# A change to a kernel

A Trainium2 kernel in raw Bass. Each change is traced through the code before it is run; then its result is given, and at the end why.

## The inputs

From the reference program:

~~~python
kernel_name = 'mk_adaln_d1_jaxref_r4_19ba95'
~~~

The reference program's inputs, by name, type and shape:

~~~text
L0_attn_u: float32 [2, 2048, 512]
L0_attn_W_in: float32 [2320, 512]
L0_attn_W_conv: float32 [1280, 1, 4]
L0_attn_b_conv: float32 [1280]
L0_attn_dt_bias: float32 [16]
L0_attn_A_log: float32 [16]
L0_attn_Dp: float32 [16]
L0_attn_norm_w: float32 [1024]
L0_attn_W_out: float32 [512, 1024]
L0_ffn_wq_gate: int32 [1408, 512]
L0_ffn_s_gate: float32 [1408]
L0_ffn_wq_up: int32 [1408, 512]
L0_ffn_s_up: float32 [1408]
L0_ffn_wq_down: int32 [512, 1408]
L0_ffn_s_down: float32 [512]
L0_c: float32 [2, 512]
L0_wmod: float32 [512, 3072]
~~~

## The kernel

This version passes the check below. Parts that the changes do not touch are left out, as marked.

~~~python
from contextlib import ExitStack
import concourse.bass as bass
from concourse import mybir
F32 = mybir.dt.float32
FR = mybir.dt.float32r
I32 = mybir.dt.int32
ALU = mybir.AluOpType
ACT = mybir.ActivationFunctionType
AX_X = mybir.AxisListType.X
P = 128
# ... lines 11 to 17 stand in the diff
    return n - 1
def after(n):
    return n + 1
def wait(eng, sem, n, per, c):
    v = count(n, per, c)
    if v > 0:
        eng.wait_ge(sem, v)
# ... lines 25 to 28 left out
def spread_gate(nc, dve, out, cols, done):
    nc.vector.tensor_copy(out, cols.unsqueeze(2).broadcast_to([P, out.shape[1], P])).then_inc(done, 1)
class Setup:
    ROWS = 3
    def __init__(self, nc, T, A, sem):
        self.nc, self.T, self.A = nc, T, A
        KD = T.D // P
        Z, X0 = T.DI - T.ZQ, T.DI + T.H
        self.c_in, self.param_in, self.row_in, self.wout_in = (
            sem(s) for s in ("c_in", "param_in", "row_in", "wout_in"))
        self.mod_in = [[sem(f"mod_in{s}_{half}") for half in range(2)] for s in range(6)]
        self.silu_c_done, self.mod_done, self.mod_read, self.cols_done, self.cols_read = (
            sem(s) for s in ("silu_c_done", "mod_done", "mod_read", "cols_done", "cols_read"))
# ... lines 42 to 44 left out
        self.win_high, self.win_low, self.const_step = sem("win_high"), sem("win_low"), sem("const_step")
# ... lines 46 to 65 left out
        T, A = self.T, self.A
# ... lines 67 to 76 left out
    def sync(self, sp, load_x):
        nc, T, A = self.nc, self.T, self.A
        KH = T.DI // P // 2
# ... lines 80 to 107 left out
    def gpsimd(self, pool, rstd):
        nc, T, A = self.nc, self.T, self.A
        step = self.const_step
        nc.gpsimd.memset(A.ident[:], 0.0).then_inc(step, 1)
        nc.gpsimd.memset(A.triu[:], 1.0).then_inc(step, 1)
        nc.gpsimd.memset(T.neg_half[:], -0.5).then_inc(step, 1)
        nc.gpsimd.memset(A.ones[:], 1.0).then_inc(step, 1)
        pool.wait_ge(step, 4)
        nc.gpsimd.affine_select(out=A.ident[:], in_=A.ident[:], compare_op=ALU.not_equal, fill=1.0,
# ... lines 117 to 123 stand in the diff
        pool.wait_ge(self.win_low, 2)
        nc.gpsimd.memset(A.raw[:, :, 0:3], 0.0).then_inc(step, 1)
        for b in range(2):
            pool.wait_ge(self.win_low, 4 + b)
            nc.gpsimd.memset(A.S[b][:], 0.0).then_inc(step, 1)
# ... lines 129 to 134 left out
        A = self.A
# ... lines 136 to 145 left out
        nc, A = self.nc, self.A
# ... lines 147 to 162 left out
        A = self.A
# ... lines 164 to 167 left out
    def wout_scale(self, act):
        A, KH = self.A, len(self.wo_stage)
# ... lines 170 to 174 left out
        A = self.A
# ... lines 176 to 181 left out
        nc, T, A = self.nc, self.T, self.A
# ... lines 183 to 198 left out
        nc, A = self.nc, self.A
# ... lines 200 to 223 left out
        T, A = self.T, self.A
# ... lines 225 to 235 left out
    def section(self, pe, s):
        KD = self.T.D // P
# ... lines 238 to 246 left out
        A = self.A
# ... lines 248 to 257 left out
        T, A = self.T, self.A
# ... lines 259 to 266 left out
        A = self.A
# ... lines 268 to 274 left out
def mixer_stage(nc, T, A, ff, ctx):
    D, DI, H, HD = T.D, T.DI, T.H, T.HD
    KD, KI = D // P, DI // P
    KH = KI // 2
    MX = T.CD // P
    SC, NC = T.SC, T.SC // P
    N = 2 * T.S // SC
    HH = H // 2
    W = HH * HD
    SP_STEPS = 17
    T_USES, A_USES = 12, 18
    X0 = DI + H
    ZQ = T.ZQ
    Z = DI - ZQ
# ... lines 289 to 295 stand in the diff
    a_filled, a_emptied = sem("a_filled"), sem("a_emptied")
    t_filled, t_emptied = sem("t_filled"), sem("t_emptied")
# ... lines 298 to 305 stand in the diff
    rstd_step, XD_done, y_summed, gate_z, gated, rs_step, out_step = (
        sem(s) for s in ("rstd_step", "XD_done", "y_summed", "gate_z", "gated", "rs_step", "out_step"))
# ... lines 308 to 324 left out
    def a_wait(eng, sem_, n, key, back):
        r, off = a_slot(n, key)
        wait(eng, sem_, n, A_USES, off + r + back)
        return accs[r % 2] if n != N else state
# ... lines 329 to 347 left out
    NWQ = T.wq.shape[0] // P
    EXTRA = (6, 11)
    assert NWQ == 2 * N + 1
    def wq_chunk(n, s):
        return 2 * n + s + sum(n >= e for e in EXTRA)
# ... lines 353 to 359 left out
    def _(sp):
# ... lines 361 to 370 left out
                    .then_inc(x_in[c], 16)
        def prologue():
# ... lines 373 to 379 stand in the diff
            q = wq_chunk(n, s)
            wait(sp, widened, q, 1, 1)
            sp.dma_start(wq_rows(T.wf, q), A.wst[:]).then_inc(wq_out, 16)
# ... lines 383 to 439 left out
    def _(pool):
# ... lines 441 to 477 left out
        def turn(n, b):
            u = before(n)
            own, bef, nxt = has_own(n), has_before(n), has_next(n)
# ... lines 481 to 493 left out
    def _(act):
        def evac_ln(n, b, turn_n):
            for j in range(2):
# ... lines 497 to 499 left out
                for q in range(2):
                    k = 2 * j + q
                    last = nc.scalar.activation(h32[:, k, :], ps[:, q * SC:(q + 1) * SC], ACT.Identity,
                                                bias=T.modc[:, 2 * (n == N), k, b:b + 1],
                                                scale=T.modc[:, 2 * (n == N) + 1, k, b:b + 1])
                last.then_inc(t_emptied, 1)
        def widen(n, s):
# ... lines 507 to 512 stand in the diff
        def widen_second(n):
            if n != N - 1:
                widen(n, 1)
        def evac_tile(n, b, m):
            ps = a_wait(act, a_filled, n, ("m", m), 1)
            wait(act, tail_step, n, 2, 0)
            wait(act, yoff_done, before(n), 2 * NC, 0)
            nc.scalar.activation(A.raw[:, m, 3:3 + SC], ps[:, 0:SC], ACT.Copy)
# ... lines 521 to 527 stand in the diff
            ps = a_wait(act, a_filled, n, ("z", j), 1)
# ... lines 529 to 531 left out
            nc.scalar.activation(A.siluz[:, c, f * W:e], ps[:, 0:e - f * W], ACT.Silu).then_inc(a_emptied, 1)
        def evac_zdt(n, b, c):
            ps = a_wait(act, a_filled, n, ("zdt", c), 1)
            if c == 0:
                wait(act, gated, before(n), NC, 0)
                wait(act, softplus_step, before(n), SP_STEPS, 0)
            nc.scalar.activation(A.zdt[b][:, c, :], ps[:, 0:ZQ + H], ACT.Copy).then_inc(a_emptied, 1)
        def silu_q(n, b):
            a_wait(act, a_emptied, n, ("zdt", 1), 1)
# ... lines 541 to 589 left out
        def first():
# ... lines 591 to 619 left out
            silu_z(n, 0)
# ... lines 621 to 626 stand in the diff
            silu_tile(n, b, 6)
# ... lines 628 to 637 left out
            exp_decay(n, 0, 0)
# ... lines 639 to 644 stand in the diff
            if bef:
                evac_x(n, u, 0)
            if own:
# ... lines 648 to 652 left out
            if bef:
# ... lines 654 to 659 stand in the diff
            if bef:
                evac_x(n, u, 1)
            if own:
                evac_tile(n, b, 4)
            if bef:
# ... lines 665 to 671 stand in the diff
                evac_tile(n, b, 6)
# ... lines 673 to 675 left out
            if own:
# ... lines 677 to 680 left out
            if bef:
                scale_out(n, u, 0)
            if own:
# ... lines 684 to 689 stand in the diff
            if own:
# ... lines 691 to 698 left out
            if own:
# ... lines 700 to 705 left out
            if own:
# ... lines 707 to 712 stand in the diff
            evac_x(n, u, 0)
# ... lines 714 to 735 left out
    def _(dve):
        def stats(n, c):
            wait(dve, x_in[c], n, 16, 16)
            wait(dve, rstd_step, n, 2 * NC, 2 * c + 2 - 2 * NC)
            wait(dve, normed, before(n), NC, c + 1)
            wait(dve, stats_step, n, 2 * NC, 2 * c + 2 - 2 * NC)
            nc.vector.bn_stats(A.bst[c][:], A.xl[c][:]).then_inc(stats_step, 1)
            wait(dve, stats_step, n, 2 * NC, 2 * c + 1)
            nc.vector.bn_aggr(A.mv[c][:], A.bst[c][:]).then_inc(stats_step, 1)
        def norm(n, turn_n, c):
            wait(dve, rstd_step, n, 2 * NC, 2 * c + 2)
            nc.vector.tensor_scalar(A.xl[c][:], A.xl[c][:], A.mv[c][:, 0:1], A.rstd[:, c:c + 1],
                                    ALU.subtract, ALU.mult).then_inc(normed, 1)
        def split_h(n, turn_n, c):
            t_wait(dve, t_emptied, turn_n, ("ln", 1), 1)
            if turn_n != -1:
                a_wait(dve, a_filled, turn_n, ("z", 3), 1)
            wait(dve, split, n, 2 * NC, 2 * c)
            s = slice(c * P, (c + 1) * P)
            h = h32[:, :, s]
            nc.vector.tensor_copy(A.hThi[:, :, s], h).then_inc(split, 1)
# ... lines 757 to 773 stand in the diff
        sp0, sp1, sp2, sp3, sp4, sp5 = A.sp
        def dt_first(n, b):
            a_wait(dve, a_emptied, n, ("zdt", 1), 1)
            wait(dve, softplus_step, n, SP_STEPS, 0)
            nc.vector.tensor_tensor(sp0[:], A.zdt[b][:, :, ZQ:ZQ + H],
                                    A.dtb[:].unsqueeze(1).broadcast_to([P, NC, H]), ALU.add) \
                .then_inc(softplus_step, 1)
# ... lines 781 to 805 stand in the diff
            wait(dve, cs_out, n, 16, 0)
            wait(dve, diff_done, n, 2 * NC, 0)
            nc.vector.tensor_copy(A.s3[:, 0:2 * NC * H], small[:, 0:2 * NC * H]).then_inc(sums_step, 1)
            wait(dve, sums_step, n, 3, 1)
            nc.vector.tensor_tensor(A.s3[:, 2 * NC * H:3 * NC * H], A.s3[:, NC * H:2 * NC * H],
                                    A.s3[:, 0:NC * H], ALU.subtract).then_inc(sums_step, 1)
            nc.vector.tensor_copy(A.csT[:], small[0:NC * H, 2 * P:3 * P]).then_inc(sums_step, 1)
        def diff(u, c, f):
            if f == 0:
                wait(dve, cs_in[c], u, 16, 16)
                wait(dve, sums_step, u, 3, 3)
# ... lines 817 to 820 left out
        def mask_G(u):
            wait(dve, G_done, u, 1, 1)
            wait(dve, M_done, u, 2 * NC, 0)
            nc.vector.tensor_tensor(A.Gm[:], small[:, 0:NC * P].rearrange("p (c l) -> p c l", c=NC),
                                    A.triu[:].unsqueeze(1).broadcast_to([P, NC, P]), ALU.mult).then_inc(G_masked, 1)
# ... lines 826 to 837 left out
        def decay_X(n, u, c):
# ... lines 839 to 843 left out
            nc.vector.tensor_tensor(A.X[:].rearrange("p (h d) -> p h d", h=H),
                                    A.X[:].rearrange("p (h d) -> p h d", h=H),
                                    A.e3[:, o:o + H].unsqueeze(2).broadcast_to([P, H, HD]),
                                    ALU.mult).then_inc(Xdec_done, 1)
        def read_yoff(n, u, b, c, f):
            wait(dve, yoff_done, u, 2 * NC, 2 * c + f + 1)
            if f == 0:
                if c:
                    t_wait(dve, t_filled, n, ("g", 0, 1), 1)
                elif u != 0:
                    t_wait(dve, t_filled, u, ("g", 1, 1), 1)
# ... lines 855 to 861 stand in the diff
                nc.vector.tensor_tensor(heads(A.S[1 - b], f), heads(A.S[1 - b], f), e3(1, c, f),
                                        ALU.mult).then_inc(S_step, 1)
        def read_ydiag(u, c, f):
            wait(dve, ydiag_done, u, 2 * NC, 2 * c + f + 1)
            wait(dve, XD_done, u, NC, c + 1)
            nc.vector.tensor_tensor(A.XD[:, f * W:(f + 1) * W], ydiag[:, 0:W], A.XD[:, f * W:(f + 1) * W],
                                    ALU.add).then_inc(ydiag_read, 1)
        def gate(n, u, b, c):
            wait(dve, yoff_read, u, 2 * NC, 2 * c + 2)
            wait(dve, ydiag_read, u, 2 * NC, 2 * c + 2)
            nc.vector.tensor_tensor(A.yt[:], A.yt[:], A.XD[:], ALU.add).then_inc(y_summed, 1)
            wait(dve, y_summed, u, NC, c + 1)
            a_wait(dve, a_emptied, u, ("z", 2 * c + 1), 1)
            nc.vector.tensor_tensor(A.yt[:, 0:Z], A.yt[:, 0:Z], A.siluz[:, c, :], ALU.mult).then_inc(gate_z, 1)
            wait(dve, siluq_done, u, 1, 1)
            nc.vector.tensor_tensor(A.yt[:, Z:], A.yt[:, Z:], A.zdt[1 - b][:, c, 0:ZQ], ALU.mult).then_inc(gated, 1)
            wait(dve, gate_z, u, NC, c + 1)
        def read_state(u, b, c, f):
# ... lines 880 to 882 left out
            nc.vector.tensor_tensor(s, state[:, 0:W], s, ALU.add).then_inc(S_step, 1)
        def low_g(n, u, c):
            wait(dve, ghi_done, u, NC, c + 1)
            ps = t_wait(dve, t_filled, n, ("g", c, 0), 1)
# ... lines 887 to 907 stand in the diff
            setup.vector(dve, lambda: [stats(0, c) for c in range(NC)], lambda: [norm(0, -1, c) for c in range(NC)],
                         lambda: [split_h(0, -1, c) for c in range(NC)])
        def first():
            n, b = 0, 0
            setup.low(dve, 2)
# ... lines 913 to 941 stand in the diff
            norm(after(n), n, 1)
# ... lines 943 to 946 left out
            split_h(after(n), n, 0)
# ... lines 948 to 954 stand in the diff
            if bef:
                mask_G(u)
                scores(u, 0, 0)
                scores(u, 0, 1)
# ... lines 959 to 984 stand in the diff
                read_yoff(n, u, b, 1, 0)
# ... lines 986 to 1021 stand in the diff
                tails(n, b)
            if nxt:
                split_h(after(n), n, 1)
            if own:
# ... lines 1026 to 1071 left out
    def _(pe):
# ... lines 1073 to 1099 left out
        def project_tile(n, m):
            ps = a_wait(pe, a_emptied, n, ("m", m), -1)
            o = X0 + m * P
            mm = product(ps[:, 0:SC],
                         [(lambda w, a, k=k: Win[w][:, k, o:o + P], lambda w, a, k=k: hT[a][:, k, :])
                          for k in range(KD)], PARTS)
            mm.then_inc(a_filled, 1)
        def project_z(n, j):
            ps = a_wait(pe, a_emptied, n, ("z", j), -1)
            c, f = divmod(j, 2)
            s = slice(c * P, (c + 1) * P)
            o, e = f * W, min((f + 1) * W, Z)
            mm = product(ps[:, 0:e - o],
                         [(lambda w, a, k=k: hT[a][:, k, s], lambda w, a, k=k: Win[w][:, k, o:e])
                          for k in range(KD)], PARTS)
            mm.then_inc(a_filled, 1)
        def scores_G(n, u, b):
            wait(pe, silu_done, u, MX, MX)
            wait(pe, sums_step, n, 3, 0)
# ... lines 1119 to 1123 left out
        def cumulate(n):
            wait(pe, softplus_step, n, SP_STEPS, SP_STEPS)
            wait(pe, G_masked, n, 1, 0)
            a = A.a[:, :, :].rearrange("p c h -> p (c h)")
            nc.tensor.matmul(small[:, 0:NC * H], A.triu[:], a, start=True, stop=True)
            nc.tensor.matmul(small[:, NC * H:2 * NC * H], A.ones[:], a, start=True, stop=True)
            mm = nc.tensor.matmul(small[0:NC * H, 2 * P:3 * P], a, A.triu[:], start=True, stop=True)
# ... lines 1131 to 1137 stand in the diff
            s = slice(c * P, (c + 1) * P)
            for f in range(2):
                wait(pe, silu_done, u, MX, 4 * f + 4)
                ps = t_wait(pe, t_emptied, n, ("x", c, f), -(n != N))
                for q in range(4):
                    mm = nc.tensor.transpose(ps[:, q * P:(q + 1) * P], A.xc[1 - b][:, 4 * f + q, s], A.ident[:])
                mm.then_inc(t_filled, 1)
        def transpose_B(n, u, b, c):
            s = slice(c * P, (c + 1) * P)
            wait(pe, silu_done, u, MX, MX - 1)
            ps = t_wait(pe, t_emptied, n, ("x", c, 2), -(n != N))
            nc.tensor.transpose(ps[:, 0:P], A.xc[1 - b][:, MX - 2, s], A.ident[:]).then_inc(t_filled, 1)
        def y_off(u, b, c, f):
            s = slice(c * P, (c + 1) * P)
            wait(pe, silu_done, u, MX, MX)
            wait(pe, yoff_read, u, 2 * NC, 2 * c + f)
# ... lines 1154 to 1160 stand in the diff
                wait(pe, S_step, before(u), 4 * NC, 0)
            nc.tensor.matmul(yoff[:, 0:W], A.xc[1 - b][:, MX - 1, s], A.S[1 - b][:, f * W:(f + 1) * W],
                             start=True, stop=True).then_inc(yoff_done, 1)
        def y_diag(n, u, c, f):
            wait(pe, M_done, u, 2 * NC, 2 * c + f + 1)
            t_wait(pe, t_emptied, n, ("x", c, f), 1)
            wait(pe, ydiag_read, u, 2 * NC, 2 * c + f)
            for h in range(HH):
                g = f * HH + h
                mm = nc.tensor.matmul(ydiag[:, h * HD:(h + 1) * HD], A.L[c][:, g, :],
                                      A.X[:, g * HD:(g + 1) * HD], start=True, stop=True)
            mm.then_inc(ydiag_done, 1)
        def states(n, u, c, f):
            wait(pe, Xdec_done, u, NC, c + 1)
            t_wait(pe, t_emptied, n, ("x", c, 2), 1)
            if f:
                wait(pe, S_step, u, 4 * NC, 4 * c + 3)
            else:
                wait(pe, S_step, u, 4 * NC, 4 * c)
            nc.tensor.matmul(state[:, 0:W], A.Btok[:], A.X[:, f * W:(f + 1) * W],
                             start=True, stop=True).then_inc(state_done, 1)
        def transpose_g(n, u, c):
            wait(pe, gated, u, NC, c + 1)
            for f in range(2):
                if n != N:
                    ps = t_wait(pe, t_emptied, n, ("g", c, f), -1)
                elif f == 0:
                    ps = t_wait(pe, t_emptied, n, ("g", c, 0), 0)
                else:
                    wait(pe, glo_done, u, NC, c + 1)
                for q in range(4):
                    k = 4 * f + q
                    mm = nc.tensor.transpose(ps[:, q * P:(q + 1) * P], A.yt[:, k * P:(k + 1) * P], A.ident[:])
                mm.then_inc(t_filled, 1)
# ... lines 1195 to 1246 left out
        def turn(n, b):
            u = before(n)
            own, bef, nxt = has_own(n), has_before(n), has_next(n)
            if bef:
                scores_G(n, u, b)
            if own:
                project_zdt(n, 0)
            if bef:
                y_off(u, b, 0, 0)
            if own:
# ... lines 1257 to 1267 stand in the diff
            if bef:
                y_diag(n, u, 0, 1)
            if own:
                project_tile(n, 2)
                project_tile(n, 3)
            if bef:
                states(n, u, 0, 0)
            if own:
# ... lines 1276 to 1290 left out
            if bef:
                y_diag(n, u, 1, 0)
            if own:
                cumulate(n)
                project_tile(n, 8)
            if bef:
                project_out(n, u, 0)
            if own:
                project_tile(n, 9)
            if bef:
                y_off(u, b, 1, 1)
            if own:
                turn_flag(n)
            if bef:
                y_diag(n, u, 1, 1)
            if own:
                project_z(n, 0)
            if bef:
                states(n, u, 1, 0)
            if own:
                project_z(n, 1)
            if bef:
                transpose_g(n, u, 1)
            if own:
                project_z(n, 2)
            if nxt:
                transpose_ln(after(n), n)
            if bef:
                states(n, u, 1, 1)
            if own:
                project_z(n, 3)
            if bef:
                project_out(n, u, 1)
        def drain(project):
# ... lines 1325 to 1327 left out
            wait(pe, split, N, 2 * NC, 2 * NC)
            project(0, 0)
            wait(pe, a_emptied, N, A_USES, -2)
# ... lines 1331 to 1360 left out
class FeedForward:
# ... lines 1362 to 1366 left out
        self.nc, self.T, self.B = nc, T, B
        self.KD, self.KH = T.D // P, T.HID // P
        self.N = len(self.TURNS)
        self.NC = [size // P for _, _, size in self.TURNS]
# ... lines 1371 to 1377 left out
        self.stats_step, self.rstd_step, self.normed, self.split, self.down_read, self.summed = (
            sem(s) for s in ("ff_stats_step", "ff_rstd_step", "ff_normed", "ff_split", "down_read", "summed"))
        self.flag_step, self.flag_turned = sem("flag_step"), sem("flag_turned")
# ... lines 1381 to 1390 left out
    def hidden_tile(self, t, part, m):
        B, KH = self.B, self.KH
# ... lines 1393 to 1399 left out
        T, B = self.T, self.B
# ... lines 1401 to 1415 left out
        B, T = self.B, self.T
# ... lines 1417 to 1430 left out
        nc, B = self.nc, self.B
# ... lines 1432 to 1442 left out
        nc, B = self.nc, self.B
# ... lines 1444 to 1451 left out
        B, q, size = self.B, self.KH * t + m, self.TURNS[t][2]
# ... lines 1453 to 1456 left out
    def evac_ln(self, act, t, tiles):
        T, B, KD = self.T, self.B, self.KD
# ... lines 1459 to 1466 left out
    def scalar(self, act):
        KD = self.KD
# ... lines 1469 to 1477 left out
        nc, B = self.nc, self.B
# ... lines 1479 to 1488 left out
        B = self.B
# ... lines 1490 to 1492 left out
    def split_h(self, dve, t):
        nc, B, KD, size = self.nc, self.B, self.KD, self.TURNS[t][2]
        for k in range(KD):
            wait(dve, self.t_emptied, t - 1, KD, k + 1)
            if k == 0:
                wait(dve, self.up_done, t, self.KH, 0)
                wait(dve, self.split, t - 1, 2 * KD, 0)
            h32, hi, lo = B.h32[:, k, 0:size], self.h(t, 0, k), self.h(t, 1, k)
            nc.vector.tensor_copy(hi, h32).then_inc(self.split, 1)
            wait(dve, self.split, t - 1, 2 * KD, 2 * k + 1)
            nc.vector.tensor_tensor(lo, h32, hi.bitcast(F32), ALU.subtract).then_inc(self.split, 1)
    def hidden(self, dve, t, m):
        nc, B, q, size = self.nc, self.B, self.KH * t + m, self.TURNS[t][2]
# ... lines 1506 to 1513 left out
        nc.vector.scalar_tensor_tensor(hid, self.ups[m % 2][:, 0:size], self.T.sup[:, m:m + 1], B.sg[m % 2][:, 0:size],
                                       ALU.mult, ALU.mult).then_inc(self.hid_step, 1)
# ... lines 1516 to 1519 left out
    def vector_flag(self, dve):
        nc, B = self.nc, self.B
# ... lines 1522 to 1528 stand in the diff
                        self.T.gate2c[:, :, b], self.rows_spread)
    def read_rows(self, dve):
# ... lines 1531 to 1534 left out
        B = self.B
# ... lines 1536 to 1560 left out
        nc, B = self.nc, self.B
# ... lines 1562 to 1568 left out
        nc, B = self.nc, self.B
# ... lines 1570 to 1584 left out
        nc, B, KD, KH = self.nc, self.B, self.KD, self.KH
# ... lines 1586 to 1631 left out
def adaln_block(nc, T):
    T.D, T.DI, T.CD, T.H, T.HD, T.S, T.HID = 512, 1024, 1280, 16, 64, 2048, 1408
    T.NIN = T.DI + T.CD + T.H
    T.SC, T.SC2 = 256, 512
    T.ZQ = 256
    KD, KI, MX, KH = T.D // P, T.DI // P, T.CD // P, T.HID // P
    NC = T.SC // P
    T.x1 = nc.dram_tensor("x1_scratch", [2, T.S, T.D], F32, kind="Internal").ap()
    T.wf = nc.dram_tensor("widened_scratch", list(T.wq.shape), F32, kind="Internal").ap()
    T.cs_d = nc.dram_tensor("sums_scratch", [NC, T.H, P], F32, kind="Internal").ap()
    with ExitStack() as outer:
        def sb(ctx, name, shape, dt=F32):
            return ctx.enter_context(nc.sbuf_tensor(name, shape, dt))
        psum = [outer.enter_context(nc.psum_tensor(f"bank{i}", [P, 512], F32)) for i in range(8)]
        T.modc = sb(outer, "modc", [P, 4, KD, 2])
        T.neg_half = sb(outer, "neg_half", [P, 1])
        T.gate2c, T.wtop = sb(outer, "gate2_cols", [P, KD, 2]), sb(outer, "wtop", [P, 1])
        T.params = sb(outer, "params", [P, MX + KI + 2 * KH + KD])
        T.sgate, T.sup = T.params[:, MX + KI:MX + KI + KH], T.params[:, MX + KI + KH:MX + KI + 2 * KH]
# ... lines 1651 to 1654 left out
        T.gate_row = [sb(outer, f"gate_row{b}", [P, T.D]) for b in range(2)]
        with ExitStack() as ctx:
# ... lines 1657 to 1661 left out
            zdt0 = sb(ctx, "z_dt0", [P, NC, T.ZQ + T.H])
            A.xl = [sb(ctx, f"x_tile{c}", [P, T.D]) for c in range(NC)]
            A.wst = sb(ctx, "wq_rows", [P, 512])
# ... lines 1665 to 1668 left out
            A.wconv, A.bconv = sb(ctx, "wconv", [P, MX, 4]), T.params[:, 0:MX]
# ... lines 1670 to 1676 stand in the diff
            A.bst = [sb(ctx, f"bn_stats{c}", [P, 6]) for c in range(NC)]
            A.mv = [sb(ctx, f"mean_var{c}", [P, 2]) for c in range(NC)]
            A.rstd, A.rs, A.ssq = (sb(ctx, s, [P, NC]) for s in ("rstd", "inv_rms", "square_sum"))
            A.tail = [sb(ctx, f"conv_tail{b}", [P, MX, 3]) for b in range(2)]
            A.xc = [xc0, sb(ctx, "xBC1", [P, MX, T.SC])]
            A.siluz = sb(ctx, "silu_z", [P, NC, T.DI - T.ZQ])
            A.zdt = [zdt0, sb(ctx, "z_dt1", [P, NC, T.ZQ + T.H])]
            A.sp = [sb(ctx, f"softplus{j}", [P, NC, T.H]) for j in range(6)]
# ... lines 1685 to 1721 left out
def kernel(**inputs):
# ... lines 1723 to 1730 left out
        return nc.dram_tensor(name, a.shape, mybir.dt.from_np(a.dtype), kind="ExternalInput").ap()
    T = Tensors()
    T.x = put("x", inputs["L0_attn_u"])
# ... lines 1734 to 1736 left out
    T.winT = put("W_inT", np.concatenate([w_in[:, :di], w_in[:, -h:], w_in[:, di:-h]], axis=1))
    T.woutT = put("W_outT", np.asarray(inputs["L0_attn_W_out"]).T)
    T.wconv = put("W_conv", inputs["L0_attn_W_conv"])
    T.bconv = put("b_conv", inputs["L0_attn_b_conv"])
    T.dtb = put("dt_bias_in", inputs["L0_attn_dt_bias"])
    T.alog = put("A_log", inputs["L0_attn_A_log"])
    T.Dp = put("Dp", inputs["L0_attn_Dp"])
    T.normw = put("norm_w", inputs["L0_attn_norm_w"])
    wq = [np.ascontiguousarray(np.asarray(inputs[f"L0_ffn_wq_{w}"]).T).reshape(-1, 512) for w in ("gate", "up", "down")]
    T.wq = put("wqT", np.concatenate(wq, axis=0))
    T.sgate_in = put("s_gate", inputs["L0_ffn_s_gate"])
    T.sup_in = put("s_up", inputs["L0_ffn_s_up"])
    T.sdown = put("s_down", inputs["L0_ffn_s_down"])
    T.cT = put("cT_in", np.asarray(inputs["L0_c"]).T)
    T.wmod = put("w_mod", inputs["L0_wmod"])
    T.out = nc.dram_tensor("out", inputs["L0_attn_u"].shape, F32, kind="ExternalOutput").ap()
# ... lines 1753 to 1755 left out
~~~

## The check

Each version is built for the chip and then run in the instruction-level simulator with its race detector on. The run must end, and the outputs must be finite and agree with the reference within bounds. A version can fail by a data race, a semaphore race, a deadlock, NaN or inf, wrong values, a read of memory that it has not written, or a refusal by the build. The simulator fills memory that was never written with NaN and refuses most reads of bytes that still belong to an earlier tile. The race detector takes semaphore waits and drains, with what follows from them, as order. Queue order serves between TensorE's matmuls and transposes, except in the row-tile case below; on another engine it does not order a compute instruction's write after an earlier compute instruction's read, whatever the distance. It also counts as data races, when nothing orders them, two engines on one PSUM bank and 32-partition quadrant, reads included; two matmuls from different row tiles of one tiling mode into one bank and quadrant; and two Pool instructions in which different Q7 cores both read or both write the same 16 partitions, the cores being counted from each operand's start partition. A wait on an engine's compute instruction covers its earlier compute instructions. Most reads of SBUF or PSUM bytes last written under another tensor's name are refused, padding included.

## Change 1, to the kernel above

~~~diff
--- before.py
+++ after.py
@@ -11,7 +11,7 @@
 EPS = 1e-5
 FLOOR = 0.25
 ZERO_POINT = 128.0
-EXACT_INT = 4096.0
+EXACT_SQUARE = 4096.0 ** 2
 def count(n, per, c):
     return n * per + c
 def before(n):
@@ -117,7 +117,6 @@
                                 base=0, pattern=[[-1, P]], channel_multiplier=1).then_inc(step, 1)
         nc.gpsimd.affine_select(out=A.triu[:], in_=A.triu[:], compare_op=ALU.is_ge, fill=0.0,
                                 base=0, pattern=[[1, P]], channel_multiplier=-1).then_inc(step, 1)
-        nc.gpsimd.memset(T.wtop[:], 0.0).then_inc(step, 1)
         for b in range(2):
             nc.gpsimd.memset(A.tail[b][:], 0.0).then_inc(step, 1)
         rstd()
@@ -289,7 +288,8 @@
     sem = lambda name: ctx.enter_context(nc.semaphore(name))
     setup = Setup(nc, T, A, sem)
     resid_in, cs_out = sem("resid_in"), sem("cs_out")
-    wq_in, wq_out, widened, measured = (sem(s) for s in ("wq_in", "wq_out", "widened", "measured"))
+    wq_in, wq_out, widened, measured, top_step = (
+        sem(s) for s in ("wq_in", "wq_out", "widened", "measured", "top_step"))
     ghi_done, glo_done = sem("ghi_done"), sem("glo_done")
     x_in, cs_in, x1_out = ([sem(f"{s}{c}") for c in range(NC)] for s in ("x_in", "cs_in", "x1_out"))
     cs_done, G_done = sem("cs_done"), sem("G_done")
@@ -298,8 +298,9 @@
     yoff_done, ydiag_done, state_done = sem("yoff_done"), sem("ydiag_done"), sem("state_done")
     silu_done, siluq_done, e3_done, edt_done, decay_done, sq_done = (
         sem(s) for s in ("silu_done", "siluq_done", "e3_done", "edt_done", "decay_done", "sq_done"))
-    stats_step, normed, split, conv_step, softplus_step, sums_step = (
-        sem(s) for s in ("stats_step", "normed", "split", "conv_step", "softplus_step", "sums_step"))
+    stats_step, normed, split, softplus_step, sums_step = (
+        sem(s) for s in ("stats_step", "normed", "split", "softplus_step", "sums_step"))
+    conv_even, conv_odd = sem("conv_even"), sem("conv_odd")
     tail_step, diff_done, G_masked, M_done, Xdec_done = (
         sem(s) for s in ("tail_step", "diff_done", "G_masked", "M_done", "Xdec_done"))
     yoff_read, ydiag_read, S_step = sem("yoff_read"), sem("ydiag_read"), sem("S_step")
@@ -373,7 +374,7 @@
             setup.sync(sp, lambda: load_x(0, 0))
         def load_wq(n, s):
             q = wq_chunk(n, s)
-            wait(sp, measured, q, 2, 0)
+            wait(sp, measured, q, 1, 0)
             wait(sp, wq_out, q, 16, 0)
             sp.dma_start(A.wst[:].bitcast(I32), wq_rows(T.wq, q)).then_inc(wq_in, 16)
         def store_wq(n, s):
@@ -507,6 +508,16 @@
             wait(act, wq_in, wq_chunk(n, s), 16, 16)
             nc.scalar.activation(A.wst[:], A.wst[:].bitcast(I32), ACT.Copy, bias=-ZERO_POINT) \
                 .then_inc(widened, 1)
+        def measure(n, s):
+            q = wq_chunk(n, s)
+            wait(act, wq_out, q, 16, 16)
+            nc.scalar.activation(A.wst[:], A.wst[:], ACT.Square, accum_out=A.wsq[:, q:q + 1]).then_inc(measured, 1)
+        def measure_extra(n):
+            if n in EXTRA:
+                measure(n, -1)
+        def measure_second(n):
+            if n != N - 1:
+                measure(n, 1)
         def widen_extra(n):
             if n in EXTRA:
                 widen(n, -1)
@@ -521,7 +532,7 @@
             nc.scalar.activation(A.xc[b][:, m, :], ps[:, 0:SC], ACT.Identity, bias=A.bconv[:, m:m + 1],
                                  scale=A.wconv[:, m, 3:4]).then_inc(a_emptied, 1)
         def silu_tile(n, b, m):
-            wait(act, conv_step, n, 3 * MX, 3 * (m + 1))
+            wait(act, (conv_even, conv_odd)[m % 2], n, 3 * MX // 2, 3 * (m // 2 + 1))
             x = A.xc[b][:, m, :]
             nc.scalar.activation(x, x, ACT.Silu).then_inc(silu_done, 1)
         def silu_z(n, j):
@@ -621,6 +632,7 @@
             silu_q(n, b)
             silu_tile(n, b, 4)
             setup.wout_hi(act)
+            measure(n, 0)
             silu_tile(n, b, 5)
             silu_z(n, 1)
             setup.wout_scale(act)
@@ -639,6 +651,7 @@
             exp_decay(n, 0, 1)
             exp_decay(n, 1, 0)
             exp_decay(n, 1, 1)
+            measure_second(n)
         def turn(n, b):
             u = before(n)
             own, bef, nxt = has_own(n), has_before(n), has_next(n)
@@ -654,6 +667,7 @@
                 evac_B(n, u, 0)
             if own:
                 evac_tile(n, b, 2)
+                widen_extra(n)
                 silu_q(n, b)
                 evac_tile(n, b, 3)
                 silu_tile(n, b, 0)
@@ -665,7 +679,7 @@
                 evac_B(n, u, 1)
             if own:
                 evac_tile(n, b, 5)
-                widen_extra(n)
+                measure_extra(n)
                 silu_tile(n, b, 1)
                 silu_tile(n, b, 2)
                 silu_tile(n, b, 3)
@@ -684,6 +698,7 @@
                 evac_tile(n, b, 9)
                 silu_z(n, 0)
                 silu_tile(n, b, 5)
+                measure(n, 0)
             if bef:
                 square(u, 1)
                 evac_g(n, u, 1)
@@ -707,6 +722,7 @@
                 exp_decay(n, 1, 0)
                 exp_sums(n)
                 exp_decay(n, 1, 1)
+                measure_second(n)
         def drain():
             n, u = N, N - 1
             ff.silu_gate(act, 0, 0)
@@ -757,17 +773,19 @@
             wait(dve, split, n, 2 * NC, 2 * c + 1)
             nc.vector.tensor_tensor(A.hTlo[:, :, s], h, A.hThi[:, :, s].bitcast(F32),
                                     ALU.subtract).then_inc(split, 1)
-        def conv(n, b, m):
-            a_wait(dve, a_emptied, n, ("m", m), 1)
-            for j in range(3):
-                if j:
-                    wait(dve, conv_step, n, 3 * MX, 3 * m + j)
-                nc.vector.scalar_tensor_tensor(A.xc[b][:, m, :], A.raw[:, m, j:j + SC], A.wconv[:, m, j:j + 1],
-                                               A.xc[b][:, m, :], ALU.mult, ALU.add).then_inc(conv_step, 1)
+        def conv(n, b, m, j):
+            done, q = (conv_even, conv_odd)[m % 2], 3 * (m // 2) + j
+            if j == 0:
+                a_wait(dve, a_emptied, n, ("m", m), 1)
+            else:
+                wait(dve, done, n, 3 * MX // 2, q)
+            nc.vector.scalar_tensor_tensor(A.xc[b][:, m, :], A.raw[:, m, j:j + SC], A.wconv[:, m, j:j + 1],
+                                           A.xc[b][:, m, :], ALU.mult, ALU.add).then_inc(done, 1)
         def tails(n, b):
             if n == N - 1:
                 return
-            wait(dve, conv_step, n, 3 * MX, 3 * MX)
+            wait(dve, conv_even, n, 3 * MX // 2, 3 * MX // 2)
+            wait(dve, conv_odd, n, 3 * MX // 2, 3 * MX // 2)
             wait(dve, tail_step, n, 2, 0)
             nc.vector.tensor_copy(A.tail[b][:], A.raw[:, :, SC:SC + 3]).then_inc(tail_step, 1)
             nc.vector.tensor_copy(A.raw[:, :, 0:3], A.tail[1 - b][:]).then_inc(tail_step, 1)
@@ -781,25 +799,32 @@
             wait(dve, softplus_step, n, SP_STEPS, 1)
             nc.vector.scalar_tensor_tensor(sp1[:], sp0[:], -1.0, sp0[:], ALU.mult, ALU.min) \
                 .then_inc(softplus_step, 1)
-        def softplus(n):
-            wait(dve, edt_done, n, 1, 1)
-            step = [2]
-            def did(ins):
-                ins.then_inc(softplus_step, 1)
-                step[0] += 1
-                wait(dve, softplus_step, n, SP_STEPS, step[0])
-            did(nc.vector.tensor_scalar(sp2[:], sp1[:], 2.0, None, ALU.add))
-            did(nc.vector.reciprocal(sp2[:], sp2[:]))
-            did(nc.vector.tensor_tensor(sp3[:], sp1[:], sp2[:], ALU.mult))
-            did(nc.vector.tensor_tensor(sp4[:], sp3[:], sp3[:], ALU.mult))
-            did(nc.vector.tensor_scalar(sp5[:], sp4[:], 1.0 / 15.0, None, ALU.mult))
-            for k in (13, 11, 9, 7, 5, 3):
-                did(nc.vector.scalar_tensor_tensor(sp5[:], sp5[:], 1.0 / k, sp4[:], ALU.add, ALU.mult))
-            did(nc.vector.scalar_tensor_tensor(sp5[:], sp5[:], 1.0, sp3[:], ALU.add, ALU.mult))
-            did(nc.vector.tensor_scalar(sp0[:], sp0[:], 0.0, None, ALU.max))
-            did(nc.vector.scalar_tensor_tensor(sp5[:], sp5[:], 2.0, sp0[:], ALU.mult, ALU.add))
-            nc.vector.tensor_tensor(A.a[:], sp5[:], A.negA[:].unsqueeze(1).broadcast_to([P, NC, H]),
-                                    ALU.mult).then_inc(softplus_step, 1)
+        def softplus(n, s):
+            if s == 0:
+                wait(dve, edt_done, n, 1, 1)
+                ins = nc.vector.tensor_scalar(sp2[:], sp1[:], 2.0, None, ALU.add)
+            else:
+                wait(dve, softplus_step, n, SP_STEPS, s + 2)
+            if s == 1:
+                ins = nc.vector.reciprocal(sp2[:], sp2[:])
+            elif s == 2:
+                ins = nc.vector.tensor_tensor(sp3[:], sp1[:], sp2[:], ALU.mult)
+            elif s == 3:
+                ins = nc.vector.tensor_tensor(sp4[:], sp3[:], sp3[:], ALU.mult)
+            elif s == 4:
+                ins = nc.vector.tensor_scalar(sp5[:], sp4[:], 1.0 / 15.0, None, ALU.mult)
+            elif 5 <= s <= 10:
+                ins = nc.vector.scalar_tensor_tensor(sp5[:], sp5[:], 1.0 / (23 - 2 * s), sp4[:], ALU.add, ALU.mult)
+            elif s == 11:
+                ins = nc.vector.scalar_tensor_tensor(sp5[:], sp5[:], 1.0, sp3[:], ALU.add, ALU.mult)
+            elif s == 12:
+                ins = nc.vector.tensor_scalar(sp0[:], sp0[:], 0.0, None, ALU.max)
+            elif s == 13:
+                ins = nc.vector.scalar_tensor_tensor(sp5[:], sp5[:], 2.0, sp0[:], ALU.mult, ALU.add)
+            elif s == 14:
+                ins = nc.vector.tensor_tensor(A.a[:], sp5[:], A.negA[:].unsqueeze(1).broadcast_to([P, NC, H]),
+                                              ALU.mult)
+            ins.then_inc(softplus_step, 1)
         def sums(n):
             wait(dve, cs_done, n, 1, 1)
             wait(dve, e3_done, n, 1, 0)
@@ -855,7 +880,7 @@
                 wait(dve, sq_done, u, NC, c)
                 wait(dve, e3_done, u, 1, 1)
                 if u == 0 and c == 0:
-                    dve.wait_ge(setup.const_step, 12)
+                    dve.wait_ge(setup.const_step, 11)
             nc.vector.tensor_tensor(heads(A.yt, f), yoff[:, 0:W].rearrange("p (h d) -> p h d", h=HH), e3(0, c, f),
                                     ALU.mult).then_inc(yoff_read, 1)
             if u != N - 1 or c == 0:
@@ -887,21 +912,12 @@
             nc.vector.tensor_tensor(A.gTlo[:, :, :].rearrange("p k t -> p (k t)"), ps[:, 0:W],
                                     A.gThi[:, :, :].rearrange("p k t -> p (k t)").bitcast(F32),
                                     ALU.subtract).then_inc(glo_done, 1)
-        def measure(n, s):
-            q = wq_chunk(n, s)
-            wait(dve, widened, q, 1, 1)
-            wait(dve, measured, q, 2, 0)
-            nc.vector.tensor_reduce(A.wm1[:], A.wst[:], AX_X, ALU.max, apply_absolute_value=True) \
-                .then_inc(measured, 1)
-            wait(dve, measured, q, 2, 1)
-            nc.vector.tensor_tensor(T.wtop[:], T.wtop[:], A.wm1[:], ALU.max).then_inc(measured, 1)
-        def measure_extra(n):
-            if n in EXTRA:
-                measure(n, -1)
-        def measure_second(n):
-            if n != N - 1:
-                measure(n, 1)
-            else:
+        def top_square(n):
+            if n == N - 1:
+                wait(dve, measured, NWQ, 1, 0)
+                nc.vector.tensor_reduce(T.wtop[:], A.wsq[:], AX_X, ALU.max).then_inc(top_step, 1)
+        def exact_flag(n):
+            if n == N - 1:
                 ff.vector_flag(dve)
                 ff.vector_spread(dve)
         def prologue():
@@ -913,29 +929,62 @@
             dve.wait_ge(setup.row_in, 16 * setup.ROWS)
             dt_first(n, b)
             setup.low(dve, 3)
-            dve.wait_ge(setup.const_step, 10)
-            conv(n, b, 0)
+            dve.wait_ge(setup.const_step, 9)
+            conv(n, b, 0, 0)
+            conv(n, b, 0, 1)
+            conv(n, b, 0, 2)
             setup.minus_A(dve)
-            conv(n, b, 1)
+            conv(n, b, 1, 0)
+            conv(n, b, 1, 1)
+            conv(n, b, 1, 2)
             setup.gate(dve, 2)
             setup.low(dve, 4)
             setup.low(dve, 5)
-            softplus(n)
-            conv(n, b, 2)
-            conv(n, b, 3)
+            softplus(n, 0)
+            softplus(n, 1)
+            softplus(n, 2)
+            softplus(n, 3)
+            softplus(n, 4)
+            softplus(n, 5)
+            softplus(n, 6)
+            softplus(n, 7)
+            softplus(n, 8)
+            softplus(n, 9)
+            softplus(n, 10)
+            softplus(n, 11)
+            softplus(n, 12)
+            softplus(n, 13)
+            softplus(n, 14)
+            conv(n, b, 2, 0)
+            conv(n, b, 2, 1)
+            conv(n, b, 2, 2)
+            conv(n, b, 3, 0)
+            conv(n, b, 3, 1)
+            conv(n, b, 3, 2)
             setup.vectors(dve, 3)
-            conv(n, b, 4)
-            conv(n, b, 5)
+            conv(n, b, 4, 0)
+            conv(n, b, 4, 1)
+            conv(n, b, 4, 2)
+            conv(n, b, 5, 0)
+            conv(n, b, 5, 1)
+            conv(n, b, 5, 2)
             sums(n)
-            conv(n, b, 6)
-            conv(n, b, 7)
+            conv(n, b, 6, 0)
+            conv(n, b, 6, 1)
+            conv(n, b, 6, 2)
+            conv(n, b, 7, 0)
+            conv(n, b, 7, 1)
+            conv(n, b, 7, 2)
             stats(after(n), 0)
             stats(after(n), 1)
             setup.vectors(dve, 4)
-            measure(n, 0)
             norm(after(n), n, 0)
-            conv(n, b, 8)
-            conv(n, b, 9)
+            conv(n, b, 8, 0)
+            conv(n, b, 8, 1)
+            conv(n, b, 8, 2)
+            conv(n, b, 9, 0)
+            conv(n, b, 9, 1)
+            conv(n, b, 9, 2)
             setup.gate(dve, 5)
             setup.scale_gate(dve)
             setup.spread(dve)
@@ -948,7 +997,6 @@
             tails(n, b)
             setup.wout_lo(dve)
             split_h(after(n), n, 1)
-            measure_second(n)
         def turn(n, b):
             u = before(n)
             own, bef, nxt = has_own(n), has_before(n), has_next(n)
@@ -959,26 +1007,57 @@
                 read_yoff(n, u, b, 0, 0)
                 scores(u, 1, 0)
                 read_yoff(n, u, b, 0, 1)
+            if own:
+                conv(n, b, 0, 0)
+            if bef:
                 read_ydiag(u, 0, 0)
             if own:
-                conv(n, b, 0)
+                conv(n, b, 0, 1)
                 dt_first(n, b)
-                conv(n, b, 1)
+                conv(n, b, 0, 2)
+                conv(n, b, 1, 0)
             if bef:
                 read_ydiag(u, 0, 1)
+            if own:
+                conv(n, b, 1, 1)
+            if bef:
                 decay_X(n, u, 0)
+            if own:
+                conv(n, b, 1, 2)
+            if bef:
                 gate(n, u, b, 0)
                 read_state(u, b, 0, 0)
             if own:
-                conv(n, b, 2)
+                conv(n, b, 2, 0)
             if bef:
                 read_state(u, b, 0, 1)
             if own:
-                conv(n, b, 3)
-                softplus(n)
+                softplus(n, 0)
+                conv(n, b, 2, 1)
+                softplus(n, 1)
+                conv(n, b, 3, 0)
+                softplus(n, 2)
+                conv(n, b, 2, 2)
+                softplus(n, 3)
+                conv(n, b, 3, 1)
+                softplus(n, 4)
+                softplus(n, 5)
+                conv(n, b, 3, 2)
+                softplus(n, 6)
+                softplus(n, 7)
             if bef:
                 scores(u, 1, 1)
+            if own:
+                softplus(n, 8)
+                softplus(n, 9)
+            if bef:
                 low_g(n, u, 0)
+            if own:
+                softplus(n, 10)
+                softplus(n, 11)
+                softplus(n, 12)
+                softplus(n, 13)
+                softplus(n, 14)
             if nxt:
                 stats(after(n), 0)
             if bef:
@@ -986,36 +1065,51 @@
             if nxt:
                 stats(after(n), 1)
             if own:
-                measure_extra(n)
+                conv(n, b, 4, 0)
                 sums(n)
-                conv(n, b, 4)
-                conv(n, b, 5)
-                conv(n, b, 6)
-                conv(n, b, 7)
+                conv(n, b, 4, 1)
+                conv(n, b, 5, 0)
+                conv(n, b, 4, 2)
+                conv(n, b, 5, 1)
+                conv(n, b, 6, 0)
+                conv(n, b, 5, 2)
+                conv(n, b, 6, 1)
+                conv(n, b, 7, 0)
+                conv(n, b, 6, 2)
+                conv(n, b, 7, 1)
             if bef:
                 read_ydiag(u, 1, 0)
-            measure(n, 0)
+            if own:
+                conv(n, b, 7, 2)
+            top_square(n)
             if bef:
                 read_yoff(n, u, b, 1, 1)
                 read_ydiag(u, 1, 1)
                 decay_X(n, u, 1)
                 gate(n, u, b, 1)
+            if own:
+                conv(n, b, 8, 0)
             if nxt:
                 norm(after(n), n, 0)
             if own:
-                conv(n, b, 8)
-            if bef:
-                low_g(n, u, 1)
+                conv(n, b, 8, 1)
             if nxt:
                 norm(after(n), n, 1)
+            if own:
+                conv(n, b, 8, 2)
+            if bef:
+                low_g(n, u, 1)
+            if own:
+                conv(n, b, 9, 0)
             if bef:
                 read_state(u, b, 1, 0)
             if own:
+                conv(n, b, 9, 1)
                 diff(n, 0, 0)
-                conv(n, b, 9)
+                conv(n, b, 9, 2)
                 diff(n, 0, 1)
                 diff(n, 1, 0)
-                measure_second(n)
+                exact_flag(n)
             if nxt:
                 split_h(after(n), n, 0)
             if own:
@@ -1131,7 +1225,7 @@
             mm.then_inc(cs_done, 1)
         def turn_flag(n):
             if n == N - 1:
-                wait(pe, measured, NWQ, 2, 0)
+                pe.wait_ge(top_step, 1)
                 wait(pe, sums_step, n, 3, 3)
                 ff.turn_flag(pe)
         def transpose_x(n, u, b, c):
@@ -1154,7 +1248,7 @@
             if u == 0 and c == 0 and f == 0:
                 pe.wait_ge(setup.gate_step, 8)
                 pe.wait_ge(setup.rows_read, 2)
-                pe.wait_ge(setup.const_step, 12)
+                pe.wait_ge(setup.const_step, 11)
             if c:
                 wait(pe, S_step, u, 4 * NC, 4 * c)
             else:
@@ -1257,11 +1351,11 @@
                 project_zdt(n, 1)
             if bef:
                 transpose_x(n, u, b, 0)
+                transpose_B(n, u, b, 0)
+            if own:
+                project_tile(n, 0)
+            if bef:
                 y_off(u, b, 0, 1)
-                transpose_B(n, u, b, 0)
-            if own:
-                project_tile(n, 0)
-            if bef:
                 y_diag(n, u, 0, 0)
             if own:
                 project_tile(n, 1)
@@ -1522,7 +1616,7 @@
         dve.wait_ge(self.flag_turned, 1)
         nc.vector.tensor_reduce(B.top1[:], self.flag_bank[0:1, 3 * P:4 * P], AX_X, ALU.max).then_inc(self.flag_step, 1)
         dve.wait_ge(self.flag_step, 1)
-        nc.vector.tensor_scalar(B.flag[:], B.top1[:], EXACT_INT, None, ALU.is_gt).then_inc(self.flag_step, 1)
+        nc.vector.tensor_scalar(B.flag[:], B.top1[:], EXACT_SQUARE, None, ALU.is_gt).then_inc(self.flag_step, 1)
     def vector_spread(self, dve):
         for b in range(2):
             spread_gate(self.nc, dve, self.B.hid[b][:].rearrange("p (k j) -> p k j", k=self.KD),
@@ -1670,7 +1764,7 @@
             A.normw, A.sdown = T.params[:, MX:MX + KI], T.params[:, MX + KI + 2 * KH:MX + KI + 2 * KH + KD]
             A.gate1c = sb(ctx, "gate1_cols", [P, KD, 2])
             A.gtmp = [sb(ctx, f"gate_sign{i}", [P, KD, 2]) for i in range(2)]
-            A.wm1 = sb(ctx, "wmax", [P, 1])
+            A.wsq = sb(ctx, "wq_squares", [P, T.wq.shape[0] // P])
             A.dtb, A.negA, A.Drow = sb(ctx, "dt_bias", [P, T.H]), sb(ctx, "negA", [P, T.H]), sb(ctx, "Drow", [P, T.H])
             A.xr = sb(ctx, "x_resid", [P, T.D])
             A.ob = sb(ctx, "branch", [P, T.D])
~~~

### Trace

1. The diff, in order.
- `EXACT_INT` becomes `EXACT_SQUARE = 4096.0 ** 2`.
- Pool loses `memset(T.wtop)`, so `const_step` has one increment fewer.
- New semaphores are `top_step`, `conv_even` and `conv_odd`; `conv_step` goes.
- `load_wq` waits `measured` at 1 per chunk.
- ACT gains `measure`: a Square of `A.wst` in place, with accumulator into `A.wsq[:, q:q+1]`.
- `silu_tile` waits on the parity semaphore.
- ACT calls: `measure(n, 0)` (in `turn` after `silu_tile(5)`, in `first` before it), `measure_extra`, `measure_second`; `widen_extra` moves earlier.
- DVE: `conv` is split by tap and `softplus` by step; `tails` waits twice.
- Const thresholds go 12 to 11 and 10 to 9.
- DVE `measure` becomes `top_square` and `exact_flag`; the DVE call order is interleaved.
- PE: `turn_flag` waits `top_step`, and `y_off(u, b, 0, 1)` moves after `project_tile(n, 0)`.
- The flag compares with `EXACT_SQUARE`; `A.wm1` becomes `A.wsq` `[P, 33]`.

2. Const counts. Four memsets, two affine selects and two tails give 8. The raw memset makes 9, and the two `A.S` memsets make 11. The thresholds 9 and 11 match. `T.wtop` is now first written by `tensor_reduce`, so no initial value is needed. This closes.

3. Chunk numbers. N = 2*2048/256 = 16 and NWQ = 33. At n=0 the chunks are 0 and 1. At n=6 they are `2*6-1+1` = 12, then 13 and 14. At n=15, s=0 gives 30+2 = 32, and s=1 is skipped. The measures total 15*2+1+2 = 33, so every column of `A.wsq` is written before a wait for 33 passes.

4. Could `measure` destroy `A.wst` before its store has read it? It waits `wq_out` at 16(q+1), the completion of store q. The next load waits `measured` at q+1, so it follows the Square. `widen` of the next chunk waits `wq_in` for that load. The buffer is ordered at each hand-over.

5. Conv taps. Tile m has q = 3*(m//2)+j on its own parity. Tap j>0 waits for q increments, which is the previous tap of the same tile as long as tiles of one parity do not interleave. In `turn`, the order 2,0 / 2,1 / 3,0 / 2,2 / 3,1 / 3,2 mixes only opposite parities. So do 4/5, 5/6 and 6/7: 4,2 precedes 6,0 and 5,2 precedes 7,0. Each parity totals 15 = 3*10//2. `silu_tile(9)` waits for 15 on odd. No fault arises here.

6. Softplus. `dt_first` gives 2 increments, then 15 steps total 17 = `SP_STEPS`. Step s from 1 on waits s+2, its predecessor; step 0 waits `edt_done`. In the turn, steps 0 to 14 are issued in order between convs that use other buffers. Closed by the count.

7. PE move. `y_off(0, 1)` waits `yoff_read` at 1, from `read_yoff(…, 0, 0)`, which DVE issues before any of its convs. `project_tile(n, 0)` between them waits only for an emptied accumulator. DVE's `read_yoff(…, 0, 1)` then waits for `y_off(0, 1)`. No printed line of that evacuation depends on the later read within the same turn, so nothing closes a loop here.

8. Now the flag at n = 15. DVE in `turn` reaches `top_square(n)`, after `conv(n, b, 7, 2)`: `wait(dve, measured, NWQ, 1, 0)`, so `measured` must be 33. Only then does it reduce and increment `top_step`. The question is which ACT instruction supplies the 33rd increment, and whether it can run. The increment for q = 32 is `measure(15, 0)`.

9. ACT's place for it is printed: `evac_tile(n, b, 9)`, `silu_z(n, 0)`, `silu_tile(n, b, 5)`, `measure(n, 0)`. The Trainium skill's PSUM page states that the ScalarE queue is strict FIFO, so `measure(15, 0)` comes after `silu_z(15, 0)`. That one begins with `a_wait(act, a_filled, n, ("z", j), 1)`: it needs the projection `project_z(15, 0)` finished.

10. PE's order in `turn`: `project_tile(n, 9)`, `y_off(u, b, 1, 1)`, `turn_flag(n)`, `y_diag(n, u, 1, 1)`, `project_z(n, 0)`. At n = 15 `turn_flag` now issues `pe.wait_ge(top_step, 1)`. Matmuls start in program order, and the wait stands in front of `project_z(15, 0)`.

11. The cycle is therefore:
- PE at `turn_flag(15)` waits for `top_step`.
- DVE `top_square(15)` waits for `measured` = 33.
- ACT `measure(15, 0)` sits behind `silu_z(15, 0)`.
- `silu_z(15, 0)` waits for `a_filled` from `project_z(15, 0)`.
- `project_z(15, 0)` is on PE behind `turn_flag(15)`.

12. Could an earlier `a_filled` increment satisfy the z wait? `a_slot` is left out, but 18 uses fit 2 zdt, 10 tiles, 4 z and 2 out projections. Before z 0, PE issues 2+10+1 = 13 of them, and z 0 is the fourteenth. Its evacuation reads that very bank, so the count must include it. In the old code DVE waited `widened`, which ACT could give without any later Square; the new dependence on `silu_z` through ACT order is what binds.

13. Does turn 15 run with `own`? `turn_flag`, `exact_flag` and `tails` all test n == N-1 inside `turn`, and `drain` takes n = N. So the path is met once, near the end of the mixer.

14. Remaining points. The Square output is fp32 in SBUF and the accumulator column is fp32 in SBUF, legal for ACT. The squares per row sum to at most 512*128^2 = 8.4M, below 4096^2, so the flag semantics hold. No earlier race appears in the printed changes.

15. Forecast: fourteen turns after the first should proceed, and in turn 15 PE, DVE and ACT should wait on one another on every schedule. No printed race or wrong value comes before it.

Verdict before the run: it deadlocks (chance of passing: 4 in 100).

### Result

The version deadlocked.

~~~text
DeadlockException: Deadlock detected!
simulate(): machine quiescent with 11 timeline(s) still parked — deadlock:
  Core 0: ACT waits for PE, PE waits for DVE, DVE waits for ACT.
  The program has branches, so an instruction said to be still to come may never run.
  Core 0: ACT is stuck at I-4229 (EventSemaphore, just before kernel.py:543): a_filled (Sem191) is 281 and must be >= 282. PE I-16459 (Matmult, kernel.py:1183) would add 1, but comes 22 instructions after I-16434, where PE is stuck; 8 more instructions would add to it.
  Core 0: PE is stuck at I-16434 (EventSemaphore, just before kernel.py:1652): top_step (Sem180) is 0 and must be >= 1. DVE I-8776 (TensorReduce, kernel.py:918) would add 1, but DVE is stuck at it.
  Core 0: DVE is stuck at I-8776 (TensorReduce, kernel.py:918): measured (Sem179) is 32 and must be >= 33. ACT I-4234 (Activation, kernel.py:514) would add 1, but comes 3 instructions after I-4229, where ACT is stuck.
  Core 0: SP is stuck at I-555 (DMACopy, kernel.py:414): ydiag_done (Sem196) is 59 and must be >=
~~~

## Trying a fix

Steps 8 to 11 found it. `measured` 32 of 33 is DVE's line, `top_step` 0 of 1 PE's, `a_filled` 281 of 282 ACT's. The cut SP line shows `ydiag_done` 59, so `y_diag(15, 14, 1, 1)`, also behind `turn_flag`, is missing. The flag must come after both.

~~~diff
--- before.py
+++ after.py
@@ -1082,5 +1082,4 @@
             if own:
                 conv(n, b, 7, 2)
-            top_square(n)
             if bef:
                 read_yoff(n, u, b, 1, 1)
@@ -1110,4 +1109,5 @@
                 diff(n, 0, 1)
                 diff(n, 1, 0)
+                top_square(n)
                 exact_flag(n)
             if nxt:
@@ -1394,7 +1394,4 @@
             if bef:
                 y_off(u, b, 1, 1)
-            if own:
-                turn_flag(n)
-            if bef:
                 y_diag(n, u, 1, 1)
             if own:
@@ -1414,4 +1411,5 @@
             if own:
                 project_z(n, 3)
+                turn_flag(n)
             if bef:
                 project_out(n, u, 1)
~~~

PE now issues `y_diag` and all four `project_z` before it waits for `top_step`, so ACT can reach `measure(15, 0)`. DVE asks for 33 only directly before `exact_flag`, after the work that the other engines need from it. No count changes. The risk is the left-out use of `flag_bank`, likely `small`, and the left-out SP order: a later flag matmul could meet another access there, or the drain could hide a second fault. Chance of passing: 79 in 100.

The patched version passed the check.

The run confirms that the repair removes the deadlock and that no second fault follows in the simulator; the patched version was not run on a chip. It cures the fault, keeps the change's new measurement, and gives up two early places: that of `turn_flag(n)` before `y_diag(n, u, 1, 1)` and the z projections, and that of `top_square(n)` before `read_yoff(n, u, b, 1, 1)`. By the printed order the DVE move is not needed for the cycle (not run alone).

"The flag must come after both" is too strong: by printed order, `measure(n, 0)` before `silu_z(n, 0)` also opens this cycle (not run; it rests on left-out SP order). "After the work that the other engines need from it" is too wide: `split_h(after(n), n, 0)` still follows `exact_flag(n)`, and PE's `drain` waits for `split`. The forecast's `small` for `flag_bank` rests on left-out lines.

## Why change 1 failed

The deciding rule comes from the Trainium skill's PSUM page: the ScalarE and VectorE queues are strict FIFO and matmuls start in program order. In the earlier passing kernel DVE computed the maximum after `widened`, so no ACT Square of `A.wst` stood behind `silu_z`. A chip keeping the failing version's waits would hang too (not run).

The trace in hindsight. The forecast was right. Steps 8 to 11 decided it: they name the same three waits as the message. Step 12's fourteenth use holds: turn 0 makes 16 uses, without the two output projections, and turns 1 to 14 make 18 each, so 268, and 268 + 14 = 282, the value ACT lacks. Step 12 counted uses while `a_slot` is left out, and the result settles that doubt. Step 14's "at most 512*128^2" rests on an input range that is not printed. The failing run stopped before the flag comparison; the patched version passed, which shows right outputs for the inputs drawn but does not prove that bound.

When work that another engine waits for moves from one engine to another, walk each trip in which it is waited for (here the last is the one that hangs) on all engines: find what stands before the producer in its new queue, and check whether that needs work queued behind the consumer's wait, or behind a wait that only the consumer can release, as `turn_flag` on PE is here.
